# A change to a kernel

A Trainium2 kernel in raw Bass. Each change is traced through the code before it is run; then its result is given, and at the end why.

## The inputs

From the reference program:

~~~python
kernel_name = 'mk_vit_tower_d2_tok_img256_r4_19ad4b'
~~~

The reference program's inputs, by name, type and shape:

~~~text
x: float32 [2, 64, 64, 64]
L0_tok_conv1_w: float32 [16, 64]
L0_tok_conv1_b: float32 [16]
L0_tok_bn_gamma: float32 [16]
L0_tok_bn_beta: float32 [16]
L0_tok_bn_mean: float32 [16]
L0_tok_bn_var: float32 [16]
L0_tok_conv2_w: float32 [9, 16]
L0_tok_conv2_b: float32 [9]
L0_attn_Wq: float32 [64, 64]
L0_attn_bq: float32 [64]
L0_attn_Wk: float32 [64, 64]
L0_attn_bk: float32 [64]
L0_attn_Wv: float32 [64, 64]
L0_attn_bv: float32 [64]
L0_attn_beta: float32 [2]
L0_ffn_Wr: float32 [64, 8]
L0_ffn_W1s: float32 [64, 256]
L0_ffn_b1s: float32 [256]
L0_ffn_W2s: float32 [256, 64]
L0_ffn_b2s: float32 [64]
L0_ffn_W1p: float32 [8, 64, 256]
L0_ffn_b1p: float32 [8, 256]
L0_ffn_W2p: float32 [8, 256, 64]
L0_ffn_b2p: float32 [8, 64]
L1_attn_Wqkv: float32 [64, 192]
L1_attn_bqkv: float32 [192]
L1_ffn_ln1_w: float32 [64]
L1_ffn_ln2_w: float32 [64]
L1_ffn_wq: float32 [64, 64]
L1_ffn_wk: float32 [32, 64]
L1_ffn_wv: float32 [32, 64]
L1_ffn_wo: float32 [64, 64]
L1_ffn_router_w: float32 [8, 64]
L1_ffn_w1: float32 [8, 170, 64]
L1_ffn_w2: float32 [8, 64, 170]
L1_ffn_w3: float32 [8, 170, 64]
~~~

## The kernel

This version passes the check below. Parts that the changes do not touch are left out, as marked.

~~~python
from contextlib import ExitStack
import numpy as np
import concourse.bass as bass
from concourse import mybir
ALU = mybir.AluOpType
ACT = mybir.ActivationFunctionType
F32 = mybir.dt.float32
BF16 = mybir.dt.bfloat16
AX = mybir.AxisListType
P = 128
B = 2
C = 64
S = 64
N = C * S
NT = N // P
T = B * NT
QB = 512
NQ = N // QB
SUB = QB // P
CR = 16
TAPS = 9
NE = 8
F0 = 256
F1 = 170
NH, NKV, HD = 4, 2, 16
ALPHA = float(np.float32(0.99))
NEG = -1e30
def stage_semaphores(nc, ctx, prefix):
# ... lines 29 to 33 left out
    def sem(name):
        taken.append(nc.alloc_semaphore(prefix + name))
        return taken[-1]
    return sem
def involution_stage(nc, t, H):
# ... lines 39 to 41 left out
    with ExitStack() as ctx:
        sb = lambda n, s, d=F32: ctx.enter_context(nc.sbuf_tensor(n, s, d))
        ps = lambda n, s, d=F32: ctx.enter_context(nc.psum_tensor(n, s, d))
        sem = stage_semaphores(nc, ctx, "")
        rows = [sb(f"x_rows{i}", [P, B, NT, S + 2]) for i in range(3)]
# ... lines 47 to 67 left out
        with nc.Block() as block:
            @block.sync
            def _(sp):
# ... lines 71 to 75 left out
                for im in range(B):
                    for i in (1, 0, 2):
                        if im == 0:
                            sp.wait_ge(zeroed[i], 1)
                        for half_p in range(2):
                            lo, hi = max(0, 1 - i), min(S, S + 1 - i)
                            src = t["x_rows"][half_p * S + lo + i - 1:half_p * S + hi + i - 1, im]
# ... lines 83 to 168 left out
def norm_stage(nc, name, H, XT, ident, centred, eps, gain=None, U=None, paired=False):
    turns = U is None
    G = 16
    NG = T // G
    W = B * C if paired else C
    with ExitStack() as ctx:
        sb = lambda n, s, d=F32: ctx.enter_context(nc.sbuf_tensor(name + n, s, d))
        sem = stage_semaphores(nc, ctx, name)
        xc = sb("centred", [P, NG, G // 2, 2, C])
        sq = sb("squares", [P, 2, G // 2, 2, C])
        st = sb("stats", [P, 4, 2, G])
        tr_ps = [ctx.enter_context(nc.psum_tensor(f"{name}tr_ps{i}", [W, G * C // W // 4, QB], F32)) for i in range(2)]
# ... lines 181 to 183 left out
        def rows(x, g):
# ... lines 185 to 188 left out
        wide = lambda i, k: stat(i, k).unsqueeze(3).broadcast_to([P, G // 2, 2, C])
        with nc.Block() as block:
            @block.vector
            def _(dve):
                n = 0
                for g in range(NG + 1):
# ... lines 195 to 204 left out
                    if 0 < g <= NG:
# ... lines 206 to 217 left out
                        src = xc[:, g - 1, :, :, :] if centred else rows(H, g - 1)
                        dst = xc[:, g - 1, :, :, :] if U is None else rows(U, g - 1)
                        dve.tensor_tensor(dst, src, wide(3, k), ALU.mult).then_inc(xn_ready, 1)
            @block.scalar
            def _(act):
                def copy_out(g):
                    act.wait_ge(transposed, g + 1)
                    out = XT[:, g * G * P * C // W:(g + 1) * G * P * C // W]
                    src = tr_ps[g % 2][:, :, :].rearrange("c a q -> c (a q)")
# ... lines 227 to 230 left out
                for g in range(NG + 1):
                    if g < NG:
# ... lines 233 to 236 left out
                        src = xc[:, g, :, :, :] if centred else rows(H, g)
# ... lines 238 to 256 left out
MAX_ROW = 32
BIAS_ROWS = MAX_ROW + 3
QUERY_PARTS, KEY_PARTS = (0, 0, 1, 0, 2, 1), (0, 1, 0, 2, 0, 1)
class AttentionShape:
    def __init__(self, causal, heads):
        self.causal, self.heads = causal, heads
        self.rows = heads * SUB
# ... lines 264 to 271 left out
        first = lambda lists: np.concatenate([[0], np.cumsum([len(x) for x in lists])]).tolist()
# ... lines 273 to 275 left out
        self.steps = self._schedule()
# ... lines 277 to 293 left out
    def _schedule(self):
        step_us, col = 0.1, 1 / 2400.
        max_cost, exp_cost = (1, 1) if self.causal else (2, 4)
        place = [j for j in range(NQ) for _ in self.units[j]]
        steps, t, dve, act = [], 0.0, 0.0, 0.0
# ... lines 299 to 369 left out
def attention_core(nc, ctx, name, sh, H, ident, identb, QT, KT, max_operands, V, mask, fin_rhs, ones):
    sb = lambda n, s, d=F32: ctx.enter_context(nc.sbuf_tensor(name + n, s, d))
    ps = lambda n, s, d=F32: ctx.enter_context(nc.psum_tensor(name + n, s, d))
    sem = stage_semaphores(nc, ctx, name + "core_")
    dt = QT.dtype
    heads, rows, halves, mr = sh.heads, sh.rows, sh.halves, sh.m_rows
# ... lines 376 to 381 left out
    o_ps = ps("o_ps", [P, QB])
    fin_ps = ps("fin_ps", [P, QB])
# ... lines 384 to 403 left out
        for step, j, i in sh.steps:
# ... lines 405 to 473 left out
        for step, j, i in sh.steps:
# ... lines 475 to 490 left out
    def vector(dve, im):
        own = 0
# ... lines 493 to 497 left out
        for step, j, i in sh.steps:
# ... lines 499 to 538 left out
    def heads_onto_h(pool, im):
        for step, j, i in sh.steps:
# ... lines 541 to 545 left out
            count = lambda k: (im * f_all + n + 2) * 3 + k
# ... lines 547 to 554 left out
        for step, j, i in sh.steps:
# ... lines 556 to 569 left out
def attention0_steps():
    steps = [("k", c) for c in range(N // 1024)] + [("q", 0)]
    rest = [("q", c) for c in range(1, NQ)] + [("v", c) for c in range(N // 1024)]
# ... lines 573 to 606 left out
def attention0_stage(nc, t, H, XT, identb):
    steps = attention0_steps()
    blocks = B * NQ
    PROBS = 4
    setup = [s for s in steps if s[0] in "kqv"]
    with ExitStack() as ctx:
        sb = lambda n, s, d=F32: ctx.enter_context(nc.sbuf_tensor("at0_" + n, s, d))
        ps = lambda n, s, d=F32: ctx.enter_context(nc.psum_tensor("at0_" + n, s, d))
        sem = stage_semaphores(nc, ctx, "at0_")
# ... lines 616 to 620 left out
        table, rest = sb("table", [P, P]), sb("table_rest", [P, P])
# ... lines 622 to 634 left out
        o_ps = ps("o_ps", [P, QB])
        fin_ps = ps("fin_ps", [P, QB])
        w_in, table_in, rows_zero, nm_zero = sem("w_in"), sem("table_in"), sem("rows_zero"), sem("nm_zero")
# ... lines 638 to 650 left out
        with nc.Block() as block:
# ... lines 652 to 672 left out
            def _(pe):
# ... lines 674 to 679 left out
                for step in steps:
                    if step[0] in "kqv":
                        c = step[1]
                        bank = exp_ps[n_setup % 2]
# ... lines 684 to 780 left out
            def _(act):
                act.wait_ge(w_in, 16 * (loads_w - 1))
                n_setup = n_exp = 0
                for step in steps:
                    if step[0] == "k":
                        c = step[1]
                        act.wait_ge(k_mm, c + 1)
                        bank = exp_ps[n_setup % 2]
# ... lines 789 to 848 left out
            def _(dve):
                dve.wait_ge(table_in, 32)
                dve.tensor_scalar(table[:, :], table[:, :], beta[:, 0:1], None, ALU.mult).then_inc(table_step, 1)
                for i, (src, dst) in enumerate(((table, rest), (rest, table), (table, None))):
                    dve.wait_ge(table_step, 2 * i + 1)
                    dve.tensor_copy(t_parts[i][:, :], src[:, :]).then_inc(table_step, 1)
                    if dst is not None:
                        dve.wait_ge(table_step, 2 * i + 2)
                        dve.tensor_tensor(dst[:, :], src[:, :], t_parts[i][:, :], ALU.subtract).then_inc(table_step, 1)
                dve.wait_ge(w_in, 16 * (loads_w - 1))
                dve.wait_ge(nm_zero, 2)
                n_setup = n_max = 0
                for step in steps:
                    if step[0] == "k":
# ... lines 863 to 866 left out
                        dve.tensor_tensor(KL[:, :, cols], KT[:, :, cols], KH[:, :, cols], ALU.subtract).then_inc(kl_ready, 1)
                    elif step[0] == "q":
                        c = step[1]
                        dve.wait_ge(q_mm, c + 1)
                        dve.tensor_scalar(QT[:, :, c * QB:(c + 1) * QB], exp_ps[n_setup % 2][:, :, :], bias[:, 0:1],
                                          C ** -0.5, ALU.add, ALU.mult).then_inc(qt_ready, 1)
                    elif step[0] == "v":
                        c = step[1]
                        dve.wait_ge(v_mm, c + 1)
                        dve.tensor_tensor(V[:, :, c * 8:(c + 1) * 8, :],
                                          exp_ps[n_setup % 2][:, :, :].rearrange("p b (k c) -> p b k c", c=C),
                                          bv[:, :].unsqueeze(1).unsqueeze(1).broadcast_to([P, B, 8, C]),
                                          ALU.add).then_inc(v_ready, 1)
                    elif step[0] == "max":
# ... lines 881 to 884 left out
                        dve.tensor_reduce(mx[:, g % 2, s, cp, :], max_ps[:, :, :], AX.X, ALU.max).then_inc(max_read, 1)
                    elif step[0] == "close":
# ... lines 887 to 892 left out
                        for i in range(3):
                            row = slice(MAX_ROW + i, MAX_ROW + i + C + 1, C)
                            dve.wait_ge(nm_step, g * 5 + 2 * i + 1)
                            part = dve.tensor_copy(nm_p[:, :, row], nm[:, i, :].unsqueeze(2).broadcast_to([P, SUB, 2]))
                            if i < 2:
                                part.then_inc(nm_step, 1)
                                dve.wait_ge(nm_step, g * 5 + 2 * i + 2)
                                dve.tensor_tensor(nm[:, i + 1, :], nm[:, i, :], nm_p[:, :, MAX_ROW + i],
                                                  ALU.subtract).then_inc(nm_step, 1)
                        part.then_inc(nm_ready, 1)
                    elif step[0] == "turn":
# ... lines 904 to 906 left out
                        for a in range(2):
                            rows = slice(a * C + MAX_ROW, a * C + MAX_ROW + 3)
                            dve.tensor_copy(QB_rows[rows, j * QB:(j + 1) * QB], turned[rows, 0:QB]).then_inc(nm_rows, 1)
                    elif step[0] == "fin":
# ... lines 911 to 913 left out
                        dve.reciprocal(rec[:, :], fin[:, :, C]).then_inc(fin_step, 1)
                        dve.wait_ge(fin_step, 2 * g + 1)
                        dve.tensor_tensor(scaled[:, :, :], fin[:, :, 0:C],
                                          rec[:, :].unsqueeze(2).broadcast_to([P, SUB, C]), ALU.mult).then_inc(fin_read, 1)
                        dve.wait_ge(fin_read, g + 1)
                        dve.tensor_tensor(H[:, tile:tile + SUB, :], H[:, tile:tile + SUB, :], scaled[:, :, :],
                                          ALU.add).then_inc(fin_step, 1)
                    if step[0] in "kqv":
                        n_setup += 1
                dve.wait_ge(fin_step, 2 * blocks)
def attention1_stage(nc, t, U, XT, ident, identb):
    sh = AttentionShape(causal=True, heads=NH)
    HQK = NH + NKV
    GT = 8
    NG = NT // GT
    with ExitStack() as ctx:
        sb = lambda n, s, d=F32: ctx.enter_context(nc.sbuf_tensor("at1_" + n, s, d))
        sem = stage_semaphores(nc, ctx, "at1_")
# ... lines 932 to 941 left out
        part = sb("parts", [P, 3, GT, HQK, HD], BF16)
# ... lines 943 to 945 left out
        w_in, x_in, filled = sem("w_in"), [sem("x_in0"), sem("x_in1")], sem("filled")
# ... lines 947 to 954 left out
        loads = [(w[:, :], t["at1_w"]), (wo[:, :], t["at1_wo"]), (cos[:, :, :], t["at1_cos"]),
                 (sin[:, :, :], t["at1_sin"]), (mask[:, :, :], t["causal_mask"])]
        q_slots, k_slots = ((0, 1, 4), (2, 3), (5,)), ((0, 2, 5), (1, 3), (4,))
        def spread(copy, slots, dst, src_heads, done):
            for p, slots_of_part in enumerate(slots):
                for s in slots_of_part:
                    ins = copy(dst[:, :, :, s, :], part[:, p, :, src_heads, :])
            ins.then_inc(done, 1)
        with nc.Block() as block:
            @block.sync
            def _(sp):
                for n in range(B * NG):
# ... lines 967 to 969 left out
                    if n == 0:
                        for dst, src in loads:
                            sp.dma_start(dst, src).then_inc(w_in, 16)
# ... lines 973 to 983 left out
            def _(pe):
                pe.wait_ge(w_in, 16 * len(loads))
# ... lines 986 to 1020 left out
            def _(act):
                with act.Fori(0, B) as im:
                    def projected_out(g):
                        for c in range(g * CG, (g + 1) * CG):
                            act.wait_ge(qkv_mm, im * NG * CG + (c + 1))
                            src = max_ps[c % 2][:, :].rearrange("p (i h d) -> p i h d", i=SUB, d=HD)
                            tiles = slice((c % CG) * SUB, (c % CG + 1) * SUB)
                            act.activation(qk[:, tiles, 0:NH, :], src[:, :, 0:NH, :], ACT.Copy, scale=HD ** -0.5)
                            act.activation(qk[:, tiles, NH:HQK, :], src[:, :, NH:HQK, :],
                                           ACT.Copy).then_inc(qk_ready, 1)
                            act.activation(V[:, c * SUB:(c + 1) * SUB, :, 0:HD],
                                           src[:, :, HQK:HQK + NKV, :], ACT.Copy).then_inc(v_ready, 1)
                    projected_out(0)
                    for g in range(NG):
# ... lines 1035 to 1039 left out
                        spread(lambda o, i: act.activation(o, i, ACT.Copy), q_slots, QA, slice(0, NH), qa_ready)
                        for c in range(g * CG, (g + 1) * CG):
                            for part_no, (_, dst, heads, bank) in enumerate(TURN):
                                act.wait_ge(turned, im * TURNS + c * len(TURN) + part_no + 1)
                                act.activation(dst[0:M_ROW, heads, c * QB:(c + 1) * QB],
                                               bank().bitcast(BF16)[0:M_ROW, :]
                                               .rearrange("p (h q) -> p h q", h=2), ACT.Copy).then_inc(turned_out, 1)
                    scalar(act, im)
            @block.vector
            def _(dve):
                dve.wait_ge(w_in, 16 * len(loads))
                half = HD // 2
                dve.sem_inc(head_step, 6)
                with dve.Fori(0, B) as im:
                    for g in range(NG):
                        dve.wait_ge(qk_ready, im * NG * CG + (g + 1) * CG)
                        tiles = slice(g * GT, (g + 1) * GT)
                        table = lambda x: x[:, tiles, :].unsqueeze(2).broadcast_to([P, GT, HQK, half])
                        lo, hi = qk[:, :, :, 0:half], qk[:, :, :, half:HD]
                        rlo, rhi = rot[:, :, :, 0:half], rot[:, :, :, half:HD]
                        own = 0
                        def step(ins):
                            nonlocal own
                            ins.then_inc(rope, 1)
                            own += 1
                            dve.wait_ge(rope, (im * NG + g) * ROPE_STEPS + own)
                        step(dve.tensor_tensor(rlo, lo, table(cos), ALU.mult))
                        step(dve.tensor_tensor(tmp[:, :, :, :], hi, table(sin), ALU.mult))
                        step(dve.tensor_tensor(rlo, rlo, tmp[:, :, :, :], ALU.subtract))
                        step(dve.tensor_tensor(rhi, hi, table(cos), ALU.mult))
                        step(dve.tensor_tensor(tmp[:, :, :, :], lo, table(sin), ALU.mult))
                        step(dve.tensor_tensor(rhi, rhi, tmp[:, :, :, :], ALU.add))
# ... lines 1072 to 1075 left out
                        step(dve.tensor_copy(part[:, 0, :, :, :], r))
                        step(dve.tensor_tensor(r, r, part[:, 0, :, :, :], ALU.subtract))
                        step(dve.tensor_copy(part[:, 1, :, :, :], r))
                        step(dve.tensor_tensor(r, r, part[:, 1, :, :, :], ALU.subtract))
                        dve.tensor_copy(part[:, 2, :, :, :], r).then_inc(parts_ready, 1)
                        dve.wait_ge(parts_ready, im * NG + g + 1)
                        if g:
                            dve.wait_ge(turned, im * TURNS + g * CG * len(TURN))
# ... lines 1084 to 1089 stand in the diff
    steps = [("logits", 0, 0)]
    for b in range(total + 7):
        if b < total:
            steps.append(("up", b, 0))
        nb, k = divmod(b - 2 - shared, per_block)
        if k == 0 and 0 <= nb < blocks:
            steps.append(("turn", nb, 0))
        n = b - 3
        if 0 <= n < total and n % per_block >= shared:
# ... lines 1099 to 1104 stand in the diff
            if n % per_block == per_block - 1:
                steps.append(("out", n // per_block, 0))
        nb, k = divmod(b - 6, per_block)
        if k == per_block - 1 and 0 <= nb < blocks:
            steps.append(("fin", nb, 0))
    return steps
def moe_stage(nc, name, t, H, XT, ident, identb, size, shared, gated, denom_eps, residual=None, out=None):
    E = NE + shared
    NB = N // QB
    HT = -(-E * size // P)
    PER = HT if gated else HT // 2
    TPU = 1 if gated else 2
    HB = 8 if gated else 6
    parts = (0, 1, 2) if gated else GATE_PARTS
    GR = len(parts) * E
    GK = C
    steps = moe_steps(PER, shared)
    gates_to = lambda n: n // PER * (PER - shared) + max(n % PER - shared + 1, 0)
    with ExitStack() as ctx:
        sb = lambda n, s, d=F32: ctx.enter_context(nc.sbuf_tensor(name + n, s, d))
        ps = lambda n, s, d=F32: ctx.enter_context(nc.psum_tensor(name + n, s, d))
        sem = stage_semaphores(nc, ctx, name)
        wr = sb("router", [2 * C, NE])
        w1 = sb("w1", [2 * C, PER, 2, P])
        w2 = sb("w2", [P, HT, C])
        pick = sb("pick", [2 * C, PER - shared, P], BF16)
        b1 = None if gated else sb("b1", [P, HT])
        b2 = None if gated else sb("b2", [E, 2, C])
        b2_part = None if gated else [sb(f"b2_part{i}", [E, C], BF16) for i in range(3)]
        b2_rows = None if gated else sb("b2_rows", [2 * C, C], BF16)
        rank = sb("rank", [P, NE])
        gate, gate_rest = sb("gate", [P, T, E]), sb("gate_rest", [P, T, E])
        gate_part = sb("gate_part", [P, 3, T, E], BF16)
        gate_cols = sb("gate_cols", [P, T, C], BF16)
        gate_t = sb("gate_t", [2 * C, N], BF16)
        logits = sb("logits", [P, T, NE])
        g = {n: sb("g_" + n, [P, T, NE]) for n in ("p", "eq", "oh", "p2")}
        col = sb("cols", [P, 4, T])
        act_out = sb("act_out", [P, 2, B, QB]) if gated else None
        hid = sb("hidden", [P, HB, TPU, B, QB])
        o_sb = sb("o_sb", [P, QB])
        up = [ps(f"up{i}", [P, B, QB]) for i in range(2)]
        gate_ps = ps("gate_ps", [P, B, QB])
# ... lines 1148 to 1154 stand in the diff
        gate_mm, weighted, down_mm = sem("gate_mm"), sem("weighted"), sem("down_mm")
        o_copied, fin_mm, fin_read, mixed = sem("o_copied"), sem("fin_mm"), sem("fin_read"), sem("mixed")
        out_written = sem("out_written")
        half = lambda a, rows=C: slice(a * C, a * C + rows)
        loads = [(w1[half(a), :, :, :], "w1") for a in range(2)] + [(pick[half(a), :, :], "pick") for a in range(2)]
        loads += [(w2[:, :, :], "w2")] + ([] if gated else [(b1[:, :], "b1"), (b2[:, 0, :], "b2")])
# ... lines 1161 to 1169 stand in the diff
                for a in range(2):
                    sp.dma_start(wr[half(a), :], t[name + "router"]).then_inc(rank_in, 16)
                sp.dma_start(rank[:, :], t["rank"].broadcast_to([P, NE])).then_inc(rank_in, 16)
                for dst, src in loads:
                    sp.dma_start(dst, t[name + src]).then_inc(w_in, 16)
                if not gated:
                    sp.wait_ge(b2_step, 5)
                    for a in range(2):
                        for i, part in enumerate(BIAS_PARTS):
                            sp.dma_start(b2_rows[a * C + i * E:a * C + (i + 1) * E, :],
                                         b2_part[part][:, :]).then_inc(b2_in, 16)
                if out is not None:
                    image = lambda x, b, nb: x[:, (b * NT + nb * SUB) * C:(b * NT + (nb + 1) * SUB) * C]
                    for nb in range(NB):
                        sp.wait_ge(mixed, 2 * (nb + 1))
                        for b in range(B):
                            sp.dma_start(image(out, b, nb), image(H[:, :, :].rearrange("p t f -> p (t f)"), b, nb)
                                         ).then_inc(out_written, 16)
                    sp.wait_ge(out_written, 16 * B * NB)
            @block.tensor
            def _(pe):
                fins = turns = 0
                for step, n, i in steps:
# ... lines 1193 to 1208 stand in the diff
                        elif n:
                            pe.wait_ge(hid_ready, 2 * (n - 1) + i + 1)
                        for a in range(B):
# ... lines 1212 to 1220 stand in the diff
                            j = n * SUB + s
                            mm = pe.transpose(turned_ps[:, s * P:(s + 1) * P],
                                              gate_cols[:, B * j:B * (j + 1), :].rearrange("p b r -> p (b r)"), identb[:, :])
                        mm.then_inc(turned, 1)
                        turns += 1
                    elif step == "gate":
                        m = gates_to(n)
# ... lines 1228 to 1235 stand in the diff
                        mm.then_inc(gate_mm, 1)
                    elif step == "down":
                        if k == 0 and nb:
                            pe.wait_ge(o_copied, nb)
                        if k == 0 and not gated:
                            pe.wait_ge(gate_in, nb + 1)
                            pe.wait_ge(b2_in, 16 * 2 * len(BIAS_PARTS))
                            for a in range(B):
                                pe.matmul(o_ps[half(a), :], b2_rows[half(a, GR), :], gate_t[half(a, GR), cols],
                                          start=True, stop=False)
                        if k < shared:
# ... lines 1247 to 1249 left out
                        for tile in range(TPU):
                            for a in range(B):
                                mm = pe.matmul(o_ps[half(a), :], w2[:, k * TPU + tile, :], hid[:, n % HB, tile, a, :],
                                               start=gated and k == 0, stop=(k + 1) * TPU == HT and tile == TPU - 1)
                        mm.then_inc(down_mm, 1)
                    elif step == "fin":
                        pe.wait_ge(o_copied, n + 1)
                        pe.wait_ge(gate_in, turns)
                        if fins:
                            pe.wait_ge(fin_read, fins)
                        for s in range(SUB):
                            mm = pe.matmul(fin_ps[:, s * P:(s + 1) * P], o_sb[:, s * P:(s + 1) * P], ident[:, :],
                                           start=True, stop=True)
                        mm.then_inc(fin_mm, 1)
# ... lines 1264 to 1287 stand in the diff
                            act.wait_ge(down_mm, n - HB + 1)
                        act.activation(hid[:, n % HB, i, :, :], up[i][:, :, :], ACT.Gelu,
                                       bias=b1[:, 2 * k + i:2 * k + i + 1]).then_inc(hid_ready, 1)
                    elif step == "up" and i == 0:
                        act.wait_ge(up_mm, 2 * n + 1)
                        if n >= 2:
                            act.wait_ge(hid_ready, n - 1)
                        act.activation(act_out[:, n % 2, :, :], up[0][:, :, :], ACT.Silu).then_inc(act_done, 1)
                    elif step == "turn":
                        act.wait_ge(turned, n + 1)
                        act.activation(gate_t[:, n * QB:(n + 1) * QB], turned_ps[:, 0:QB], ACT.Copy).then_inc(gate_in, 1)
                    elif step == "out":
                        act.wait_ge(down_mm, (n + 1) * PER)
                        if n:
                            act.wait_ge(fin_mm, n)
                        act.activation(o_sb[:, :], o_ps[:, :], ACT.Copy).then_inc(o_copied, 1)
            @block.gpsimd
            def _(pool):
                pool.memset(gate_cols[:, :, :], 0.0).then_inc(cols_zero, 1)
                pool.memset(gate[:, :, :], 1.0).then_inc(cols_zero, 1)
                if residual is not None:
                    for nb in range(NB):
                        blk = slice(nb * SUB, (nb + 1) * SUB)
                        pool.wait_ge(mixed, 2 * nb + 1)
                        pool.tensor_tensor(by_tile(H[:, :, :])[:, blk], by_tile(H[:, :, :])[:, blk],
# ... lines 1313 to 1324 stand in the diff
                        dve.tensor_copy(b2_part[i][:, :], b2[:, i % 2, :]).then_inc(b2_step, 1)
                        dve.wait_ge(b2_step, 2 * i + 1)
                        if i < 2:
# ... lines 1328 to 1390 stand in the diff
                        if n >= HB:
                            dve.wait_ge(down_mm, n - HB + 1)
                        dve.tensor_tensor(hid[:, n % HB, 0, :, :], act_out[:, n % 2, :, :], up[1][:, :, :],
                                          ALU.mult).then_inc(hid_ready, 1)
                    elif step == "gate":
                        m = gates_to(n)
                        dve.wait_ge(hid_ready, TPU * (n + 1))
                        dve.wait_ge(gate_mm, m)
# ... lines 1399 to 1406 stand in the diff
                        if residual is not None and n:
                            dve.wait_ge(mixed, 2 * n)
                        h = by_tile(H[:, :, :])[:, blk]
                        dve.tensor_tensor(h, h, fin, ALU.add).then_inc(fin_read, 1)
                        if residual is not None:
                            dve.wait_ge(fin_read, n + 1)
                            dve.sem_inc(mixed, 1)
                dve.wait_ge(fin_read, NB)
def linear_attention_stage(nc, t, H, XT):
    NBL = 2 * NQ
    with ExitStack() as ctx:
        sb = lambda n, s, d=F32: ctx.enter_context(nc.sbuf_tensor("lin_" + n, s, d))
        ps = lambda n, s, d=F32: ctx.enter_context(nc.psum_tensor("lin_" + n, s, d))
        sem = stage_semaphores(nc, ctx, "lin_")
# ... lines 1421 to 1431 left out
        state = sb("state", [C, B, NT + 1, C])
        qk_ps, kv_ps = ps("qk_ps", [P, 2, QB]), ps("kv_ps", [P, 2, SUB, 2 * C])
        sc_ps, st_ps, out_ps = ps("sc_ps", [P, SUB, P]), ps("st_ps", [C, SUB, C]), ps("out_ps", [P, SUB, C])
        w_in, proj, q_ready, k_ready, kv_ready, kd_ready, qd_ready = (
            sem(n) for n in ("w_in", "proj", "q_ready", "k_ready", "kv_ready", "kd_ready", "qd_ready"))
        scored, pr_ready, st_mm, st_ready, out_mm, out_read, zeroed = (
            sem(n) for n in ("scored", "pr_ready", "st_mm", "st_ready", "out_mm", "out_read", "zeroed"))
        loads = [(w[:, :], t["lin_w"]), (b_qk[:, :], t["lin_b_qk"]), (b_kv[:, :], t["lin_b_kv"].broadcast_to([P, 2 * C])),
                 (decay[:, :], t["lin_decay"]), (q_decay[:, :], t["lin_q_decay"].broadcast_to([C, P])),
                 (k_decay[:, :], t["lin_k_decay"])]
        first = lambda n: (n % B) * N + (n // B) * QB
        with nc.Block() as block:
            @block.sync
            def _(sp):
                for dst, src in loads:
                    sp.dma_start(dst, src).then_inc(w_in, 16)
            @block.tensor
            def _(pe):
                pe.wait_ge(w_in, 16 * len(loads))
                for n in range(NBL + 2):
                    if n < NBL:
# ... lines 1453 to 1456 left out
                        x = XT[:, first(n):first(n) + QB]
# ... lines 1458 to 1492 left out
            def _(act):
                act.wait_ge(w_in, 16 * len(loads))
# ... lines 1495 to 1507 left out
            def _(dve):
                dve.memset(state[:, :, 0, :], 0.0).then_inc(zeroed, 1)
                dve.wait_ge(zeroed, 1)
                dve.wait_ge(w_in, 16 * len(loads))
                for n in range(NBL + 2):
                    if n < NBL:
# ... lines 1514 to 1516 left out
                        dve.tensor_scalar(q_t[:, n % BUFS, :], qk_ps[0:C, n % 2, :], b_qk[0:C, :], C ** -0.5, ALU.add,
                                          ALU.mult).then_inc(q_ready, 1)
                        dve.tensor_tensor(kv[:, n % BUFS, :, :], kv_ps[:, n % 2, :, :],
                                          b_kv[:, :].unsqueeze(1).broadcast_to([P, SUB, 2 * C]),
                                          ALU.add).then_inc(kv_ready, 1)
                        dve.wait_ge(q_ready, n + 1)
                        dve.tensor_tensor(qd_t[:, n % BUFS, :].rearrange("c (i q) -> c i q", i=SUB),
                                          q_t[:, n % BUFS, :].rearrange("c (i q) -> c i q", i=SUB),
                                          q_decay[:, :].unsqueeze(1).broadcast_to([C, SUB, P]),
                                          ALU.mult).then_inc(qd_ready, 1)
                    if 1 <= n <= NBL:
# ... lines 1528 to 1531 left out
                        dve.tensor_tensor(pr[:, m % 2, :, :], sc_ps[:, :, :],
                                          decay[:, :].unsqueeze(1).broadcast_to([P, SUB, P]),
                                          ALU.mult).then_inc(pr_ready, 1)
                        dve.wait_ge(st_mm, m + 1)
                        for i in range(SUB):
                            c = (m // B) * SUB + i
                            ins = dve.scalar_tensor_tensor(out=state[:, m % B, c + 1, :], in0=state[:, m % B, c, :],
                                                           scalar=float(ALPHA ** P), in1=st_ps[:, i, :],
                                                           op0=ALU.mult, op1=ALU.add)
                            if i < SUB - 1:
                                ins.then_inc(zeroed, 1)
                                dve.wait_ge(zeroed, m * (SUB - 1) + i + 2)
                        ins.then_inc(st_ready, 1)
                    if n >= 2:
# ... lines 1546 to 1548 left out
                        dve.tensor_tensor(H[:, tile:tile + SUB, :], H[:, tile:tile + SUB, :], out_ps[:, :, :],
                                          ALU.add).then_inc(out_read, 1)
def tower(nc, t, out):
    with ExitStack() as ctx:
        sb = lambda n, s, d=F32: ctx.enter_context(nc.sbuf_tensor(n, s, d))
        H = sb("H", [P, T, C])
# ... lines 1555 to 1585 left out
def final_stages(nc, t, H, ident, identb, gains, out):
    with ExitStack() as ctx:
        U = ctx.enter_context(nc.sbuf_tensor("U", [P, T, C], F32))
# ... lines 1589 to 1601 left out
def key_bias_rows():
    table = bias_table()
    low_type = mybir.dt.np(BF16)
    parts, rest = [], table
    for _ in range(3):
        parts.append(rest.astype(low_type))
        rest = rest - parts[-1].astype(np.float32)
    rows = np.zeros((2, BIAS_ROWS, N), low_type)
# ... lines 1610 to 1628 left out
    after = (n[None, :] > n[:, None]) * np.float32(NEG)
# ... lines 1630 to 1706 left out
~~~

## The check

Each version is built for the chip and then run in the instruction-level simulator with its race detector on. The run must end, and the outputs must be finite and agree with the reference within bounds. A version can fail by a data race, a semaphore race, a deadlock, NaN or inf, wrong values, a read of memory that it has not written, or a refusal by the build. The simulator fills memory that was never written with NaN and refuses most reads of bytes that still belong to an earlier tile.

## Change 1, to the kernel above

~~~diff
--- before.py
+++ after.py
@@ -1084,6 +1084,7 @@
                         spread(dve.tensor_copy, k_slots, KA, slice(NH, HQK), ka_ready)
                     vector(dve, im)
 GATE_PARTS, BIAS_PARTS = (0, 0, 0, 1, 1, 2), (0, 1, 2, 0, 1, 0)
+LATE_LOGITS = 2
 def moe_steps(per_block, shared):
     blocks = N // QB
     total = blocks * per_block
@@ -1099,6 +1100,8 @@
             steps.append(("gate", n, 0))
         if b < total:
             steps.append(("up", b, 1))
+        if b < LATE_LOGITS:
+            steps.append(("logits", b + 1, 0))
         n = b - 4
         if 0 <= n < total:
             steps.append(("down", n, 0))
@@ -1148,7 +1151,9 @@
         o_ps = ps("o_ps", [P, QB])
         fin_ps = ps("fin_ps", [P, QB])
         rank_in, w_in, logits_mm, logits_in = sem("rank_in"), sem("w_in"), sem("logits_mm"), sem("logits_in")
-        gate_step, exp_ready, cols_zero = sem("gate_step"), sem("exp_ready"), sem("cols_zero")
+        gate_step, gate_step_rest = sem("gate_step"), sem("gate_step_rest")
+        first_centred, rest_centred = sem("first_centred"), sem("rest_centred")
+        exp_ready, cols_zero, first_cols = sem("exp_ready"), sem("cols_zero"), sem("first_cols")
         cols_ready, turned, gate_in = sem("cols_ready"), sem("turned"), sem("gate_in")
         b2_step, b2_in = sem("b2_step"), sem("b2_in")
         up_mm, act_done, hid_ready = sem("up_mm"), sem("act_done"), sem("hid_ready")
@@ -1161,9 +1166,87 @@
         fin = fin_ps[:, :].rearrange("p (s b c) -> p s b c", s=SUB, b=B)
         turned_ps = fin_ps[:, :].bitcast(BF16)
         by_tile = lambda x: x.rearrange("p (b t) c -> p t b c", b=B)
-        GATE_STEPS = 27 if denom_eps else 26
-        PIECES = 6
-        first_ps, later_ps = (o_ps, fin_ps), (gate_ps[:, 0, :], gate_ps[:, 1, :])
+        first_ps, later_ps = (gate_ps[:, 0, :], gate_ps[:, 1, :]), (o_ps, fin_ps)
+        late = [SUB + i * (NT - SUB) // LATE_LOGITS for i in range(LATE_LOGITS + 1)]
+        def gating(eng, stepped, blocks, reduces):
+            own = 0
+            def step_done(ins):
+                nonlocal own
+                ins.then_inc(stepped, 1)
+                own += 1
+                eng.wait_ge(stepped, own)
+            def over_experts(dst, src, op):
+                if reduces:
+                    step_done(eng.tensor_reduce(dst, src, AX.X, op))
+                    return
+                width = NE // 2
+                while width > 1:
+                    low = tree[:, 0:src.shape[1], width:2 * width]
+                    step_done(eng.tensor_tensor(low, src[:, :, 0:width], src[:, :, width:2 * width], op))
+                    src, width = low, width // 2
+                step_done(eng.tensor_tensor(dst.unsqueeze(2), src[:, :, 0:1], src[:, :, 1:2], op))
+            def wide(a):
+                return a.unsqueeze(2).broadcast_to([P, a.shape[1], NE])
+            def centre(rows, done):
+                p, peak = g["p"][:, rows, :], col[:, 0, rows]
+                over_experts(peak, logits[:, rows, :], ALU.max)
+                eng.tensor_tensor(p, logits[:, rows, :], wide(peak), ALU.subtract).then_inc(done, 1)
+            for nb in blocks:
+                rows = slice(nb * SUB * B, (nb + 1) * SUB * B)
+                p, eq, oh, p2 = (g[n][:, rows, :] for n in ("p", "eq", "oh", "p2"))
+                c = [col[:, i, rows] for i in range(4)]
+                ranks = rank[:, :].unsqueeze(1).broadcast_to([P, SUB * B, NE])
+                whole, rest, part = gate[:, rows, :], gate_rest[:, rows, :], [gate_part[:, i, rows, :] for i in range(3)]
+                def first_max(src, largest):
+                    over_experts(c[largest], src, ALU.max)
+                    step_done(eng.tensor_tensor(eq, src, wide(c[largest]), ALU.is_equal))
+                    step_done(eng.tensor_tensor(eq, eq, ranks, ALU.mult))
+                    over_experts(c[3], eq, ALU.max)
+                if nb == 0:
+                    eng.wait_ge(rank_in, 16 * 3)
+                    eng.wait_ge(logits_in, B)
+                    centre(rows, first_centred)
+                elif nb == 1:
+                    eng.wait_ge(logits_in, 2 * B)
+                    centre(slice(B * SUB, T), rest_centred)
+                    yield
+                eng.wait_ge(exp_ready, min(nb, 1) + 1)
+                over_experts(c[0], p, ALU.add)
+                step_done(eng.reciprocal(c[1], c[0]))
+                step_done(eng.tensor_tensor(p, p, wide(c[1]), ALU.mult))
+                yield
+                first_max(p, 0)
+                yield
+                step_done(eng.tensor_tensor(oh, eq, wide(c[3]), ALU.is_equal))
+                step_done(eng.scalar_tensor_tensor(out=p2, in0=oh, scalar=-2.0, in1=p, op0=ALU.mult, op1=ALU.add))
+                yield
+                first_max(p2, 1)
+                yield
+                step_done(eng.tensor_tensor(eq, eq, wide(c[3]), ALU.is_equal))
+                step_done(eng.tensor_tensor(oh, oh, eq, ALU.add))
+                step_done(eng.tensor_tensor(c[2], c[0], c[1], ALU.add))
+                yield
+                if denom_eps:
+                    step_done(eng.tensor_scalar(c[2], c[2], denom_eps, None, ALU.add))
+                step_done(eng.reciprocal(c[3], c[2]))
+                step_done(eng.tensor_tensor(p, p, wide(c[3]), ALU.mult))
+                yield
+                eng.wait_ge(cols_zero, 2)
+                step_done(eng.tensor_tensor(whole[:, :, 0:NE], p, oh, ALU.mult))
+                step_done(eng.tensor_copy(part[0], whole))
+                step_done(eng.tensor_tensor(rest, whole, part[0], ALU.subtract))
+                yield
+                step_done(eng.tensor_copy(part[1], rest))
+                step_done(eng.tensor_tensor(rest, rest, part[1], ALU.subtract))
+                step_done(eng.tensor_copy(part[2], rest))
+                yield
+                first = 0
+                for i in range(3):
+                    times = parts.count(i)
+                    eng.tensor_copy(gate_cols[:, rows, first * E:(first + times) * E].rearrange("p t (r e) -> p t r e", e=E),
+                                    part[i].unsqueeze(2).broadcast_to([P, SUB * B, times, E])).then_inc(cols_ready if nb else first_cols, 1)
+                    first += times
+                yield
         with nc.Block() as block:
             @block.sync
             def _(sp):
@@ -1193,16 +1276,17 @@
                     nb, k = divmod(n, PER)
                     cols = slice(nb * QB, (nb + 1) * QB)
                     if step == "logits":
-                        pe.wait_ge(rank_in, 16 * 3)
-                        for j in range(NT):
+                        if n == 0:
+                            pe.wait_ge(rank_in, 16 * 3)
+                        for j in range(late[n - 1], late[n]) if n else range(SUB):
                             for a in range(B):
-                                bank = first_ps[a] if j < SUB else later_ps[a]
+                                bank = later_ps[a] if n else first_ps[a]
                                 mm = pe.matmul(bank[:, j * NE:(j + 1) * NE], XT[half(a), j * P:(j + 1) * P],
                                                wr[half(a), :], start=True, stop=True)
-                            if j in (SUB - 1, NT - 1):
-                                mm.then_inc(logits_mm, 1)
-                        pe.wait_ge(w_in, 16 * len(loads))
-                        pe.wait_ge(cols_zero, 2)
+                        mm.then_inc(logits_mm, 1)
+                        if n == 0:
+                            pe.wait_ge(w_in, 16 * len(loads))
+                            pe.wait_ge(cols_zero, 2)
                     elif step == "up":
                         if n and gated:
                             pe.wait_ge(hid_ready if i else act_done, n)
@@ -1212,9 +1296,12 @@
                             mm = pe.matmul(up[i][:, a, :], w1[half(a), k, i, :], XT[half(a), cols], start=True, stop=True)
                         mm.then_inc(up_mm, 1)
                     elif step == "turn":
-                        pe.wait_ge(cols_ready, 3 * (n + 1))
                         if n:
+                            pe.wait_ge(cols_ready, 3 * n)
                             pe.wait_ge(gate_in, n)
+                        else:
+                            pe.wait_ge(first_cols, 3)
+                            pe.wait_ge(logits_in, 2 * B)
                         if fins:
                             pe.wait_ge(fin_read, fins)
                         for s in range(SUB):
@@ -1228,8 +1315,6 @@
                         pe.wait_ge(gate_in, nb + 1)
                         if m > 1:
                             pe.wait_ge(weighted, m - 1)
-                        else:
-                            pe.wait_ge(logits_in, 2 * B)
                         for a in range(B):
                             mm = pe.matmul(gate_ps[:, a, :], pick[half(a, GK), k - shared, :], gate_t[half(a, GK), cols],
                                            start=True, stop=True)
@@ -1264,24 +1349,23 @@
                         fins += 1
             @block.scalar
             def _(act):
-                def exponentials(nb):
-                    rows = slice(nb * SUB * B, (nb + 1) * SUB * B)
-                    act.wait_ge(gate_step, GATE_STEPS * nb + 2)
+                def exponentials(rows, centred):
+                    act.wait_ge(centred, 1)
                     act.activation(g["p"][:, rows, :], g["p"][:, rows, :], ACT.Exp).then_inc(exp_ready, 1)
                 for step, n, i in steps:
                     k = n % PER
-                    if step == "logits":
-                        for c, (t0, t1) in enumerate(((0, SUB), (SUB, NT))):
-                            act.wait_ge(logits_mm, c + 1)
-                            for b in range(B):
-                                src = (later_ps if c else first_ps)[b][:, t0 * NE:t1 * NE]
-                                act.activation(logits[:, B * t0:B * t1, :].rearrange("p (t b) e -> p b t e", b=B)[:, b],
-                                               src.rearrange("p (t e) -> p t e", e=NE), ACT.Copy).then_inc(logits_in, 1)
-                            if c == 0:
-                                exponentials(0)
-                        act.wait_ge(w_in, 16 * len(loads))
-                    elif step == "gate" and k == shared + 1 and n // PER + 1 < NB:
-                        exponentials(n // PER + 1)
+                    if step == "logits" and n in (0, LATE_LOGITS):
+                        src, t0, t1 = (later_ps, SUB, NT) if n else (first_ps, 0, SUB)
+                        act.wait_ge(logits_mm, n + 1)
+                        for b in range(B):
+                            act.activation(logits[:, B * t0:B * t1, :].rearrange("p (t b) e -> p b t e", b=B)[:, b],
+                                           src[b][:, t0 * NE:t1 * NE].rearrange("p (t e) -> p t e", e=NE),
+                                           ACT.Copy).then_inc(logits_in, 1)
+                        if n == 0:
+                            exponentials(slice(0, B * SUB), first_centred)
+                            act.wait_ge(w_in, 16 * len(loads))
+                    elif step == "gate" and n == shared + 1:
+                        exponentials(slice(B * SUB, T), rest_centred)
                     elif step == "up" and not gated:
                         act.wait_ge(up_mm, 2 * n + i + 1)
                         if n >= HB:
@@ -1313,12 +1397,6 @@
                                            by_tile(residual[:, :, :])[:, blk], ALU.add).then_inc(mixed, 1)
             @block.vector
             def _(dve):
-                own = 0
-                def step_done(ins):
-                    nonlocal own
-                    ins.then_inc(gate_step, 1)
-                    own += 1
-                    dve.wait_ge(gate_step, own)
                 if not gated:
                     dve.wait_ge(w_in, 16 * len(loads))
                     for i in range(3):
@@ -1328,63 +1406,16 @@
                             dve.tensor_tensor(b2[:, (i + 1) % 2, :], b2[:, i % 2, :], b2_part[i][:, :],
                                               ALU.subtract).then_inc(b2_step, 1)
                             dve.wait_ge(b2_step, 2 * i + 2)
-                def gating(nb, piece):
-                    rows = slice(nb * SUB * B, (nb + 1) * SUB * B)
-                    p, eq, oh, p2 = (g[n][:, rows, :] for n in ("p", "eq", "oh", "p2"))
-                    c = [col[:, i, rows] for i in range(4)]
-                    wide = lambda a: a.unsqueeze(2).broadcast_to([P, SUB * B, NE])
-                    ranks = rank[:, :].unsqueeze(1).broadcast_to([P, SUB * B, NE])
-                    def first_max(src, largest):
-                        step_done(dve.tensor_reduce(c[largest], src, AX.X, ALU.max))
-                        step_done(dve.tensor_tensor(eq, src, wide(c[largest]), ALU.is_equal))
-                        step_done(dve.tensor_tensor(eq, eq, ranks, ALU.mult))
-                        step_done(dve.tensor_reduce(c[3], eq, AX.X, ALU.max))
-                    if piece == 0:
-                        dve.wait_ge(logits_in, B * (min(nb, 1) + 1))
-                        step_done(dve.tensor_reduce(c[0], logits[:, rows, :], AX.X, ALU.max))
-                        step_done(dve.tensor_tensor(p, logits[:, rows, :], wide(c[0]), ALU.subtract))
-                    elif piece == 1:
-                        dve.wait_ge(exp_ready, nb + 1)
-                        step_done(dve.tensor_reduce(c[0], p, AX.X, ALU.add))
-                        step_done(dve.reciprocal(c[1], c[0]))
-                        step_done(dve.tensor_tensor(p, p, wide(c[1]), ALU.mult))
-                        dve.wait_ge(rank_in, 16 * 3)
-                        first_max(p, 0)
-                    elif piece == 2:
-                        step_done(dve.tensor_tensor(oh, eq, wide(c[3]), ALU.is_equal))
-                        step_done(dve.scalar_tensor_tensor(out=p2, in0=oh, scalar=-2.0, in1=p, op0=ALU.mult, op1=ALU.add))
-                        first_max(p2, 1)
-                    elif piece == 3:
-                        step_done(dve.tensor_tensor(eq, eq, wide(c[3]), ALU.is_equal))
-                        step_done(dve.tensor_tensor(oh, oh, eq, ALU.add))
-                        step_done(dve.tensor_tensor(c[2], c[0], c[1], ALU.add))
-                        if denom_eps:
-                            step_done(dve.tensor_scalar(c[2], c[2], denom_eps, None, ALU.add))
-                        step_done(dve.reciprocal(c[3], c[2]))
-                        step_done(dve.tensor_tensor(p, p, wide(c[3]), ALU.mult))
-                    elif piece == 4:
-                        dve.wait_ge(cols_zero, 2)
-                        whole, rest, part = gate[:, rows, :], gate_rest[:, rows, :], [gate_part[:, i, rows, :] for i in range(3)]
-                        step_done(dve.tensor_tensor(whole[:, :, 0:NE], p, oh, ALU.mult))
-                        step_done(dve.tensor_copy(part[0], whole))
-                        step_done(dve.tensor_tensor(rest, whole, part[0], ALU.subtract))
-                        step_done(dve.tensor_copy(part[1], rest))
-                        step_done(dve.tensor_tensor(rest, rest, part[1], ALU.subtract))
-                        step_done(dve.tensor_copy(part[2], rest))
-                    elif piece == 5:
-                        first = 0
-                        for i in range(3):
-                            times = parts.count(i)
-                            dve.tensor_copy(gate_cols[:, rows, first * E:(first + times) * E]
-                                            .rearrange("p t (r e) -> p t r e", e=E),
-                                            gate_part[:, i, rows, :].unsqueeze(2).broadcast_to([P, SUB * B, times, E])
-                                            ).then_inc(cols_ready, 1)
-                            first += times
+                first_gates = gating(dve, gate_step, range(1), True)
+                gates = gating(dve, gate_step_rest, range(1, NB), True)
+                PIECES = 9
                 for step, n, i in steps:
                     nb, k = divmod(n, PER)
-                    if step == "logits":
-                        for piece in range(PIECES):
-                            gating(0, piece)
+                    if step == "logits" and n == 0:
+                        for _ in first_gates:
+                            pass
+                    elif step == "logits" and n == LATE_LOGITS:
+                        next(gates)
                     elif step == "up" and i == 1 and gated:
                         dve.wait_ge(act_done, n + 1)
                         dve.wait_ge(up_mm, 2 * n + 2)
@@ -1399,8 +1430,10 @@
                         tile = hid[:, n % HB, :, :, :]
                         dve.tensor_tensor(tile, tile, gate_ps[:, :, :].unsqueeze(1).broadcast_to([P, TPU, B, QB]),
                                           ALU.mult).then_inc(weighted, 1)
-                        if k - shared < PIECES and nb + 1 < NB:
-                            gating(nb + 1, k - shared)
+                        done, slots = k - shared, PER - 1
+                        if nb + 1 < NB:
+                            for _ in range(PIECES * done // slots, PIECES * (done + 1) // slots):
+                                next(gates)
                     elif step == "fin":
                         blk = slice(n * SUB, (n + 1) * SUB)
                         dve.wait_ge(fin_mm, n + 1)
~~~

### Trace

1. Hunks in order.
 - `moe_steps`: new `LATE_LOGITS = 2`; steps ("logits", 1) and ("logits", 2) after the second `up` of b = 0 and b = 1.
 - Semaphores: `gate_step_rest`, `first_centred`, `rest_centred`, `first_cols` added.
 - `first_ps` becomes the two `gate_ps` banks, `later_ps` becomes `o_ps` and `fin_ps`. `late` and the generator `gating` are added.
 - PE logits split into three steps; `turn` gets a first-block branch; `gate` loses its `logits_in` wait.
 - ACT: copies at logits steps 0 and 2; two exponentials in place of one per block.
 - DVE: inline `gating(nb, piece)` replaced by two generators, `first_gates` and `gates`, with `PIECES = 9`.

2. Logits indices. SUB = 4 and NT = 32, so `late` = [4, 18, 32]. Step 0 covers j = 0..3, step 1 covers 4..17, step 2 covers 18..31. Columns `j * NE` run to 256, inside a 512-column bank. ACT at n = 2 reads columns 32..255 of `later_ps`, all written by steps 1 and 2. `logits_mm` counts 1, 2, 3; ACT waits for `n + 1`, which is 1 and 3. The coverage is complete.

3. Does `start=True` on many matmuls in one bank lose data? Each is its own single-matmul group. The Trainium skill's PSUM page states that the first matmul clears the written bits of the bank, not its data, so earlier columns survive. The two row halves `a` write different banks (`first_ps[a]`, `later_ps[a]`), so the row-tile collision does not arise.

4. Are `o_ps` and `fin_ps` free early? The first turn, which writes `turned_ps` in `fin_ps`, stands at b = 2 + shared, after both late logits steps. It waits `logits_in, 2 * B`, thus for ACT's four copies. The first `down`, writing `o_ps`, is at b = 4 or later and follows that turn on PE only if the turn comes first. For shared 0 or 1 the turn is at b = 2 or 3, so it does. The first `gate`, at b = 3 + shared, also follows it. The removed `logits_in` wait is thereby replaced.

5. Order at startup. PE step 0 raises `logits_mm` to 1; ACT raises `logits_in` to 2; DVE runs `first_gates`: it waits `rank_in`, `logits_in, B`, does the maximum and subtraction, and raises `first_centred`. ACT's exponential raises `exp_ready` to 1, and DVE finishes and raises `first_cols` to 3. PE needs `cols_zero, 2` from the Pool memsets alone. No cycle.
 In the gated case PE's up(1,1) waits `hid_ready, 1`, which DVE raises after `first_gates`. Then logits 2 follows; ACT reaches its copy after up(1,0), and DVE's `next(gates)` waits `logits_in, 4`. That closes also.

6. Same-engine dependences in `gating`. Each `step_done` increments and waits on `stepped`. The centring subtraction has no `step_done`; the next writer of `c[0]`, `over_experts(c[0], p, ALU.add)`, comes after `exp_ready`, which comes after `first_centred` or `rest_centred`. So both p and the peak column are ordered. For the rest, `centre(slice(B * SUB, T), ...)` covers tiles 8..63 and ACT exponentiates the same slice. Blocks 2..7 wait `exp_ready, 2`, already met. `own` starts at 0 in each generator, and each generator has its own semaphore, so the counts agree.

7. The name `tree` has no visible definition. Both calls pass `reduces=True`, and `over_experts` returns before touching it. It is never evaluated.

8. Can the second exponential deadlock? ACT issues it at gate n = shared + 1. With PER − 1 below 10, DVE already asks for `exp_ready, 2` at gate n = shared, after raising `weighted`. ACT must first pass up(shared + 3, 1) and up(shared + 4, 0). In the ungated case those wait on `up_mm` only, since n stays below HB = 6; PE's `up` waits on ACT's own `hid_ready`, and PE's intervening gate or down needs nothing later from DVE. In the gated case HT is at least 11, so `9 * 1 // slots` is 0 and DVE asks first at gate n = shared + 1; before that it has done up(shared + 3, 1), which meets ACT's `hid_ready, n - 1`. No cycle.

9. Piece schedule. Per block there are nine yields: normalise, first maximum, mask, second maximum, sum, renormalise, gate, parts, columns. Block 1 has one more, used by logits step 2. Total 1 + 7 × 9 = 64.
 The turn of block nb + 1 is at b = (nb + 1)·PER + 2 + shared and comes before the gate of the same b. Last gate of block nb: b = (nb + 1)·PER + 2. For shared = 0 the turn precedes that last gate, so the pieces must end at done = PER − 2, which `slots = PER - 1` gives. For shared = 1 the last done is PER − 2, again exactly nine pieces.

10. What of done = PER − 1, reached only when shared = 0? The range is 9 to `9 * PER // (PER - 1)`. For PER ≥ 11 this is 9 to 9, empty. For PER = 8 it is 9 to 10, one extra `next` per block, and the generator would run out in the last block with StopIteration.
 Which PER occurs? The ungated stage shares one gate over two tiles, fitting size 256: PER = 8 for shared 0, PER = 9 for shared 1. The gated stage at 170 has PER = 11 or 12. Three of these give exactly nine; only ungated with shared 0 breaks. The calls of `moe_stage` are left out, so the value of `shared` for the ungated stage cannot be settled.

11. Turn semaphores. Block 0 waits `first_cols, 3`; block n waits `cols_ready, 3 * n`, raised only by `gates`, three per block in DVE order. For block 1 with PER = 12, shared 1, the ninth piece is at done = 10, gate n = 11, b = 14; the turn is at b = 15. Middle and last blocks repeat this by the same offsets. `logits_in`, `exp_ready` and `cols_ready` each have one incrementing engine, so no wait can be met by another engine's increment.

12. Weighing. Banks, counts and orders close. The riskiest new access is the late logits in `o_ps` and `fin_ps`; `pe.wait_ge(logits_in, 2 * B)` in the first turn closes it. The one open point is step 10, a build-time stop if the ungated stage has no shared expert. The choice of `PER - 1` fits both shared values in its ordering, and the remaining combinations are exact, so a pass is the forecast, with that reservation.

Verdict before the run: it passes the check (chance of passing: 70 in 100).

### Result

The version passed the check.

## Why change 1 passed

A near version deadlocked:

~~~text
DeadlockException: Deadlock detected!
simulate(): machine quiescent with 18 timeline(s) still parked — deadlock:
  core 0 I-23848: parked on SemWait { wait: SyncWait { sync_type: semaphore, id: 115, ant_name: Some("moe1_mixed"), wait_mode: sem_ge_imm, wait_value: Some(2), wait_reg: None }, receive_overhead_ns: 0 }
  core 0 I-24093: parked on SemWait { wait: SyncWait { sync_type: semaphore, id: 128, ant_name: Some("moe1_cols_ready"), wait_mode: sem_ge_imm, wait_value: Some(3), wait_reg: None }, receive_overhead_ns: 12 }
[cut]
~~~

From that version to this one:

~~~diff
--- before.py
+++ after.py
@@ -1431,5 +1431,5 @@
                         dve.tensor_tensor(tile, tile, gate_ps[:, :, :].unsqueeze(1).broadcast_to([P, TPU, B, QB]),
                                           ALU.mult).then_inc(weighted, 1)
-                        done, slots = k - shared, PER - shared
+                        done, slots = k - shared, PER - 1
                         if nb + 1 < NB:
                             for _ in range(PIECES * done // slots, PIECES * (done + 1) // slots):
~~~

Most fragile is the deadline for finishing the next block's gate columns. In `moe_steps`, `turn` of block 1 stands at b = PER + 2 + shared, and the gate of n = PER − 1 at b = PER + 2. With shared = 0 both share a b, and the turn is appended first. PE then waits `pe.wait_ge(cols_ready, 3 * n)` before issuing that last gate matmul, while DVE takes that gate's pieces only after `dve.wait_ge(gate_mm, m)`.

The ninth piece alone raises `cols_ready`. `slots = PER - 1` ends it at done = PER − 2: for PER = 11 at done 9, gate 9, b = 12, before the turn at b = 13.

The near version's `PER - shared` differs only for shared = 0. There it is 11, and the ninth piece falls at done 10, gate 10, b = 13: PE needs the columns and DVE needs PE's gate. The message's `moe1_cols_ready` with value 3 is that turn of block 1. `moe1_mixed` at 2 is downstream, likely the output DMA queue, since the first `fin` comes later. So moe1 has shared = 0; PER = 11 is likely (size 170), since its call is not printed.

The deciding rule comes from the code: a blocking wait holds that engine's later instructions. The message confirms the stall.

On a chip. No chip run of this version is shown, and a pass in the simulator leaves that open.

The trace in hindsight. The forecast was right. Step 9 decided it: for shared = 0 the turn precedes the last gate, so the pieces must end at done = PER − 2, and `slots = PER - 1` does that; this is the line the near version lacked. Recounted: `late` is 4, 18, 32; nine yields per block; 9 × 11 // 10 = 9 and 9 × 8 // 7 = 10.

Step 12 named the late logits as riskiest, though the near run shows the slot count. Step 10's doubt rested on the left-out `moe_stage` calls. The pass settles that no stage here exhausts its generator, so an ungated stage with PER = 8 and shared = 0 is not in use.

To carry over. When work for the next block is spread over this block's steps, compute the step that takes the last piece for each configuration, and check that it precedes, in the consumer's own issue order, the wait for that piece's semaphore.
